# A change to a kernel

A Trainium2 kernel in raw Bass. Each change is traced through the code before it is run; then its result is given, and at the end why.

## The inputs

The reference program's inputs, by name, type and shape:

~~~text
L0_attn_x: float32 [8, 512, 128]
L0_attn_ln_g: float32 [128]
L0_attn_ln_b: float32 [128]
L0_attn_Wq: float32 [128, 128]
L0_attn_bq: float32 [128]
L0_attn_Wk: float32 [128, 128]
L0_attn_bk: float32 [128]
L0_attn_Wv: float32 [128, 128]
L0_attn_bv: float32 [128]
L0_attn_Wp: float32 [128, 128]
L0_attn_Wo: float32 [128, 128]
L0_attn_bo: float32 [128]
L0_attn_u_bias: float32 [16, 8]
L0_attn_v_bias: float32 [16, 8]
L0_ffn_rW: float32 [128, 8]
L0_ffn_rb: float32 [8]
L0_ffn_W1: float32 [8, 128, 512]
L0_ffn_b1: float32 [8, 512]
L0_ffn_W2: float32 [8, 512, 128]
L0_ffn_b2: float32 [8, 128]
L0_ffn_sW1: float32 [2, 128, 512]
L0_ffn_sb1: float32 [2, 512]
L0_ffn_sW2: float32 [2, 512, 128]
L0_ffn_sb2: float32 [2, 128]
L0_c: float32 [8, 128]
L0_wmod: float32 [128, 768]
L1_attn_Wq: float32 [128, 128]
L1_attn_Wk: float32 [128, 128]
L1_attn_Wv: float32 [128, 128]
L1_attn_Wo: float32 [128, 128]
L1_attn_lq1: float32 [8]
L1_attn_lk1: float32 [8]
L1_attn_lq2: float32 [8]
L1_attn_lk2: float32 [8]
L1_ffn_router_w: float32 [8, 128]
L1_ffn_router_b: float32 [8]
L1_ffn_w1: float32 [8, 128, 512]
L1_ffn_b1: float32 [8, 512]
L1_ffn_w2: float32 [8, 512, 128]
L1_ffn_b2: float32 [8, 128]
L1_ffn_gamma: float32 [128]
L1_ffn_beta: float32 [128]
L1_c: float32 [8, 128]
L1_wmod: float32 [128, 768]
~~~

## The kernel

This version passes the check below. Parts that the changes do not touch are left out, as marked.

~~~python
import math
from contextlib import ExitStack
import concourse.bass as bass
from concourse import mybir
F32 = mybir.dt.float32
BF16 = mybir.dt.bfloat16
ALU = mybir.AluOpType
ACT = mybir.ActivationFunctionType
AX_X = mybir.AxisListType.X
P = 128
B = 8
S = 512
D = 128
NB = S // P
HG = 4
GH = 4
DH = 8
NG = B * HG
# ... lines 19 to 38 left out
def build(nc, a, out):
    with ExitStack() as ctx:
        def sb(name, shape, dt=F32, scope=ctx):
            return scope.enter_context(nc.sbuf_tensor(name, shape, dt))
        def sem(name):
            return ctx.enter_context(nc.semaphore(name))
# ... lines 45 to 62 left out
        ident = sb("ident", [P, P])
# ... lines 64 to 101 left out
        pairs = [ctx.enter_context(nc.psum_tensor(f"pair{i}", [P, 2 * S], F32)) for i in range(3)]
        turn_bank = ctx.enter_context(nc.psum_tensor("turn", [P, S], F32))
        out_bank = ctx.enter_context(nc.psum_tensor("outsum", [P, S], F32))
        bank = [pairs[i // 2][:, (i % 2) * S:(i % 2 + 1) * S] for i in range(6)] + [turn_bank, out_bank]
# ... lines 106 to 130 left out
        const_loads = [(ident[:, :], a["c_ident"]), (masks_f[:, :], a["c_masks"]),
# ... lines 132 to 153 left out
        def setup_v(v):
# ... lines 155 to 158 left out
            vec_e.tensor_tensor(qu_bias[:, :], col["bq"], col["u"], ALU.add).then_inc(setup_dve, 1)
            vec_e.tensor_tensor(qv_bias[:, :], col["bq"], col["v"], ALU.add).then_inc(setup_dve, 1)
            vec_e.tensor_tensor(sh_bias[:, :], col["sb2a"], col["sb2b"], ALU.add).then_inc(setup_dve, 1)
            vec_e.tensor_copy(identb[:, :], ident[:, :]).then_inc(setup_dve, 1)
# ... lines 163 to 168 left out
            vec_e.tensor_scalar(silu_b[:, :], silu_a[:, :], 1.0, None, ALU.add).then_inc(setup_dve, 1)
# ... lines 170 to 179 left out
            for m in (CA, CB):
                vec_e.tensor_scalar(mod_sb[:, :, :, m], mod_sb[:, :, :, m], 1.0, None, ALU.add).then_inc(setup_dve, 1)
# ... lines 182 to 190 left out
            vec_e.scalar_tensor_tensor(out=gates, in0=g_t, scalar=-1.0, in1=g_s, op0=ALU.add,
# ... lines 192 to 195 left out
            for i in range(2):
                v.wait_ge(setup_dve, sat(S_DVE, f"lam_p{i + 1}"))
                vec_e.tensor_reduce(lam_t[:, i:i + 1], lam_t[:, 8 + i * DH:8 + (i + 1) * DH], AX_X,
                                    ALU.add).then_inc(setup_dve, 1)
# ... lines 200 to 202 left out
            vec_e.tensor_scalar(lam_t[:, 5:6], lam_t[:, 4:5], -LAMBDA_INIT, None, ALU.add).then_inc(setup_dve, 1)
# ... lines 204 to 260 left out
        prob = [sb(f"prob{i}", [P, S + P], F32, heads_scope) for i in range(4)]
        prob_t = [sb(f"prob_t{i}", [P, GH, NB, P], F32, heads_scope) for i in range(2)]
        neg_max = [sb(f"neg_max_h0_{i}", [P, NB * GH], F32, heads_scope) for i in range(2)]
        nm_sb = sb("nm_sb", [NB * GH, P], F32, heads_scope)
# ... lines 265 to 296 left out
        class Count:
            def __init__(self, name):
                self.sem, self.credit = sem(name), CREDIT
                counts.append(self)
            def at(self, value):
                return value + self.credit
        class Steps:
# ... lines 304 to 306 left out
            def at(self, step, b):
                return self.credit * (b + 1) + self.steps.index(step) + 1
        class Layernorm:
# ... lines 310 to 339 left out
            def affine(self, v, tag, b, dst, mul, add, dve_steps):
                v.wait_ge(dve_steps.sem, dve_steps.at(f"{tag}_norm", b))
                nc.vector.tensor_scalar(dst[:, :], self.normed[:, :], mul, add, ALU.mult, ALU.add).then_inc(dve_steps.sem, 1)
# ... lines 343 to 432 left out
        def proj_v(v):
# ... lines 434 to 444 left out
            def biases(b):
                v.wait_ge(p2_pe.sem, p2_pe.at("q", b))
                ve.tensor_scalar(qu[:, :], bank[0][:, :], qu_bias[:, :], SCALE, ALU.add, ALU.mult).then_inc(p2_dve.sem, 1)
                v.wait_ge(p2_pool.sem, p2_pool.at("qv_3", b - 1))
                ve.tensor_scalar(qv[:, :], bank[0][:, :], qv_bias[:, :], SCALE, ALU.add, ALU.mult).then_inc(p2_dve.sem, 1)
                v.wait_ge(p2_pe.sem, p2_pe.at("k", b))
                ve.tensor_scalar(kt[:, :], bank[1][:, :], col["bk"], None, ALU.add).then_inc(p2_dve.sem, 1)
# ... lines 452 to 495 left out
        def proj_pool(g):
# ... lines 497 to 506 left out
            nc.gpsimd.tensor_tensor(down_b2[:, :], down_b[:, :], down_b[:, :], ALU.add).then_inc(p_bias, 1)
# ... lines 508 to 515 left out
        def proj_a(act):
            def values(b):
# ... lines 518 to 521 left out
                for t in range(NB):
                    last = nc.scalar.copy(vx[:, :, t, :, 0:DH],
                                          bank[3][:, t * P:(t + 1) * P].rearrange("p (g h d) -> p g h d", g=HG, h=GH))
                last.then_inc(p2_act.sem, 1)
            def edges(b):
                act.wait_ge(edge_stored.sem, edge_stored.at(16 * b))
                act.wait_ge(p2_pe.sem, p2_pe.at("edge", b))
                nc.scalar.copy(edge[:, 0:S - 1], bank[5][:, 0:S - 1]).then_inc(p2_act.sem, 1)
            def body(adaln_of, norm_of, project_of):
                if norm_of is not None:
                    ln1.square(act, "b", norm_of, p1_dve, p1_act)
                if adaln_of is not None:
                    ln0.square(act, "a", adaln_of, p0_dve, p0_act)
                if norm_of is not None:
                    ln1.log(act, "b", norm_of, p1_pe, p1_act)
                if adaln_of is not None:
                    ln0.log(act, "a", adaln_of, p0_pe, p0_act)
                if norm_of is not None:
                    ln1.exp(act, "b", norm_of, p1_act)
                if adaln_of is not None:
                    ln0.exp(act, "a", adaln_of, p0_act)
                if project_of is not None:
                    values(project_of)
                    edges(project_of)
            act.wait_ge(p_init, 4)
            for t in range(PROJ_STAGES - 1):
                body(*elements(t, PROJ_STAGES))
            with act.Fori(PROJ_STAGES - 1, B) as t:
                body(*elements(t, PROJ_STAGES))
            for t in range(B, B + PROJ_STAGES - 1):
                body(*elements(t, PROJ_STAGES))
        def proj_t(pe):
            def turn(b):
                pe.wait_ge(x_loaded.sem, x_loaded.at(16 * (b + 1)))
                pe.wait_ge(p0_dve.sem, p0_dve.at("x_t", b - 1))
                for t in range(NB):
                    mm = nc.tensor.transpose(bank[4][:, t * P:(t + 1) * P], x_tok[:, t, :], ident[:, :])
                mm.then_inc(p0_pe.sem, 1)
            def mean_a(b):
                pe.wait_ge(p0_dve.sem, p0_dve.at("x_t", b))
                ln0.mean(xt, p0_pe)
            def mean_b(b):
                pe.wait_ge(p0_dve.sem, p0_dve.at("a_mod", b))
                ln1.mean(ht, p1_pe)
            def project_qk(b):
                pe.wait_ge(p1_dve.sem, p1_dve.at("b_mod", b))
                pe.wait_ge(p2_dve.sem, p2_dve.at("k", b - 1))
                nc.tensor.matmul(bank[0][:, :], w0[:, 0:P], xn[:, :], start=True, stop=True).then_inc(p2_pe.sem, 1)
                nc.tensor.matmul(bank[1][:, :], w0[:, P:2 * P], xn[:, :], start=True, stop=True).then_inc(p2_pe.sem, 1)
            def project_v(b):
                pe.wait_ge(p2_act.sem, p2_act.at("v_x", b - 1))
                nc.tensor.matmul(bank[2][:, :], w0[:, 2 * P:3 * P], xn[:, :], start=True, stop=True).then_inc(p2_pe.sem, 1)
                for t in range(NB):
                    nc.tensor.matmul(bank[3][:, t * P:(t + 1) * P], xn[:, t * P:(t + 1) * P], w0[:, 3 * P:4 * P],
                                     start=True, stop=False)
                    mm = nc.tensor.matmul(bank[3][:, t * P:(t + 1) * P], ones_row[:, :], rows[:, 0:P],
                                          start=False, stop=True)
                mm.then_inc(p2_pe.sem, 1)
            def edges(b):
                pe.wait_ge(p2_dve.sem, p2_dve.at("edge_prod", b))
                pe.wait_ge(p2_act.sem, p2_act.at("edge", b - 1))
                nc.tensor.matmul(bank[5][:, :], head_ones[:, :], edge_prod[:, :], start=True, stop=True
                                 ).then_inc(p2_pe.sem, 1)
            def body(adaln_of, norm_of, project_of):
                if adaln_of is not None:
                    turn(adaln_of)
                if norm_of is not None:
                    mean_b(norm_of)
                if adaln_of is not None:
                    mean_a(adaln_of)
                if project_of is not None:
                    project_qk(project_of)
                if norm_of is not None:
                    ln1.var(pe, "b", norm_of, p1_act, p1_pe)
                if adaln_of is not None:
                    ln0.var(pe, "a", adaln_of, p0_act, p0_pe)
                if project_of is not None:
                    project_v(project_of)
                    edges(project_of)
            pe.wait_ge(p_init, 4)
            for t in range(PROJ_STAGES - 1):
                body(*elements(t, PROJ_STAGES))
            with pe.Fori(PROJ_STAGES - 1, B) as t:
                body(*elements(t, PROJ_STAGES))
            for t in range(B, B + PROJ_STAGES - 1):
                body(*elements(t, PROJ_STAGES))
        def layer0_heads():
            tag = "h0_"
# ... lines 610 to 616 stand in the diff
            val_loaded = [Count(tag + f"val_loaded{i}") for i in range(2)]
            rot_ready, rot_used = Count(tag + "rot_ready"), Count(tag + "rot_used")
            a_steps = Count(tag + "a_steps")
# ... lines 620 to 626 stand in the diff
            heads_init = sem(tag + "heads_init")
            N_INIT = 12
            ring_of = {}
            for s in range(UNITS0):
                ring_of[len(ring_of)] = ("score", s)
                if s in ROT_SLOTS:
                    ring_of[len(ring_of)] = ("rot", ROT_SLOTS.index(s))
            place = {v: k for k, v in ring_of.items()}
            def g_of(r, par):
                return 2 * r + par
            def first(g):
                return isinstance(g, int) and g == 0
            def by_slot(g, t, lag):
                s = t - lag
                if s >= 0:
                    return g, s
                return (None, None) if first(g) else (g - 1, s + UNITS0)
            def load_pos(sp, g, par):
                load_q_stack(sp, qvs[par], one(qv_d, g), pos_loaded[par].sem)
                load_k_stack(sp, wps[par], one(ws_d, g % HG), pos_loaded[par].sem)
            def load_qk(sp, g, par):
                load_q_stack(sp, qs[par], one(qs_d, g), qk_loaded[par].sem)
                load_k_stack(sp, ks[par], one(ks_d, g), qk_loaded[par].sem)
            def load_val(sp, g, par):
                sp.dma_start(val[par][:, :, :, :].rearrange("p t h d -> p (t h d)"), one(vx_d, g)).then_inc(val_loaded[par].sem, 16)
# ... lines 652 to 658 stand in the diff
            def sp_group(sp, g, par, nxt):
                if nxt is not None:
                    gn, pn = nxt
                    sp.wait_ge(score_ready.sem, score_ready.at(UNITS0 * g + 1))
                    load_qk(sp, gn, pn)
                    if not (isinstance(gn, int) and gn + 1 >= NG):
                        sp.wait_ge(rot_ready.sem, rot_ready.at(GH * (g + 1)))
                        load_pos(sp, gn + 1, par)
                store(sp, g - 1)
                if nxt is not None:
                    sp.wait_ge(pv_done.sem, pv_done.at(NB * g))
                    load_val(sp, gn, pn)
            def sp_all(sp):
                sp.wait_ge(heads_init, N_INIT)
                load_pos(sp, 0, 0)
                load_qk(sp, 0, 0)
                load_pos(sp, 1, 1)
                load_val(sp, 0, 0)
                sp_group(sp, 0, 0, (1, 1))
                sp_group(sp, 1, 1, (2, 0))
                with sp.Fori(1, NG // 2 - 1) as r:
                    sp_group(sp, g_of(r, 0), 0, (g_of(r, 1), 1))
                    sp_group(sp, g_of(r, 1), 1, (g_of(r + 1, 0), 0))
                sp_group(sp, NG - 2, 0, (NG - 1, 1))
                sp_group(sp, NG - 1, 1, None)
                store(sp, NG - 1)
                sp.wait_ge(out_stored.sem, out_stored.at(16 * NG))
                sp.wait_ge(nm_stored.sem, nm_stored.at(16 * NG))
            def pair_free(pe, g, idx, rotates):
                at, group = idx - 3, g
                while True:
                    if at < 0:
                        at, group = at + RING, group - 1
                    kind, n = ring_of.get(at, (None, None))
                    if kind == "score" or (kind == "rot" and (rotates or group is not g)):
                        break
                    at -= 3
                if kind == "score":
                    pe.wait_ge(exp_done.sem, exp_done.at(UNITS0 * group + n + 1))
                else:
                    pe.wait_ge(rot_used.sem, rot_used.at(2 * (GH * (group + 1) + n) + 2))
            def pe_rotate(pe, n, r, par, h, pair):
                if h == 0:
                    pe.wait_ge(pos_loaded[par].sem, pos_loaded[par].at(2 * LOAD_DMAS * (r + 1)))
                for k in range(2):
                    mm = nc.tensor.matmul(pair[:, k * S:(k + 1) * S], wps[par][:, h, k * P:(k + 1) * P], qvs[par][:, h, :],
                                          start=True, stop=True)
                mm.then_inc(rot_ready.sem, 1)
            def turn_block(g, s, jb):
                ib, h = s // GH, s % GH
# ... lines 709 to 720 stand in the diff
                low, up = i0 + P, S - i0
                idx = place["score", s]
                pair = pairs[idx % 3]
                lo_ap, up_ap = pair[:, S - low:S], pair[:, S:S + up]
                if s == 0:
                    pe.wait_ge(qk_loaded[par].sem, qk_loaded[par].at(2 * LOAD_DMAS * (r + 1)))
                pair_free(pe, g, idx, rotates)
                if first(g) and s == 0:
                    pe.wait_ge(rot_used.sem, rot_used.at(2 * GH))
                q_blk = qs[par][0:KM, h, i0:i0 + P]
# ... lines 731 to 736 stand in the diff
                    pe.wait_ge(a_steps.sem, a_steps.at(3 * (GH * g + h) + 3))
                nc.tensor.matmul(lo_ap, hi_low, pe_hi[:, S:S + low], start=False, stop=False, skip_group_check=True)
                if gt is not None:
                    pe.wait_ge(diag_added.sem, diag_added.at(UNITS0 * gt + st + 1))
                    turn_free(pe, gt, st)
                    turn_block(gt, st, 0)
                nc.tensor.matmul(up_ap, hi_up, pe_hi[:, i0:S], start=False, stop=False, skip_group_check=True)
                if gt is not None:
                    turn_block(gt, st, 1)
                nc.tensor.matmul(lo_ap, hi_low, pe_lo[:, S:S + low], start=False, stop=False, skip_group_check=True)
                if gt is not None:
                    turn_block(gt, st, 2)
                nc.tensor.matmul(up_ap, hi_up, pe_lo[:, i0:S], start=False, stop=False, skip_group_check=True)
                if gt is not None:
                    turn_block(gt, st, 3).then_inc(turned.sem, 1)
                nc.tensor.matmul(lo_ap, lo_low, pe_hi[:, S:S + low], start=False, stop=False, skip_group_check=True)
                nc.tensor.matmul(up_ap, lo_up, pe_hi[:, i0:S], start=False, stop=False, skip_group_check=True)
                nc.tensor.matmul(pair[:, S - P:S], identb[:, :], mask_low, start=False, stop=True, skip_group_check=True)
                n_up = P + 1 if ib < NB - 1 else P
                nc.tensor.matmul(pair[:, S:S + n_up], identb[:, :], mask_up[:, 0:n_up], start=False, stop=True,
                                 skip_group_check=True).then_inc(score_ready.sem, 1)
            def pe_turn(pe, g, s):
                pe.wait_ge(diag_added.sem, diag_added.at(UNITS0 * g + s + 1))
                turn_free(pe, g, s)
# ... lines 761 to 773 stand in the diff
                for jb in range(NB):
                    for h in range(GH):
                        mm = nc.tensor.matmul(out_bank[32 * h:32 * h + 32, ib * P:(ib + 1) * P], val[par][:, jb, h, :],
                                              prob_t[ib % 2][:, h, jb, :], start=(jb == 0), stop=(jb == NB - 1),
                                              skip_group_check=True)
                mm.then_inc(pv_done.sem, 1)
            def pe_group(pe, g, r, par, nxt):
                for s in range(UNITS0):
                    pe_unit(pe, g, r, par, s, nxt is not None)
                    if s in ROT_SLOTS and nxt is not None:
                        h = ROT_SLOTS.index(s)
# ... lines 785 to 792 stand in the diff
                        pe_pv(pe, g, r, par, s // GH - 1)
            def pe_all(pe):
                for h in range(GH):
                    if h == 3:
                        pe.wait_ge(rot_used.sem, rot_used.at(2))
                    pe_rotate(pe, 0, 0, 0, h, pairs[h % 3])
                pe_group(pe, 0, 0, 0, (1, 0, 1))
                pe_group(pe, 1, 0, 1, (2, 1, 0))
                with pe.Fori(1, NG // 2 - 1) as r:
                    pe_group(pe, g_of(r, 0), r, 0, (g_of(r, 1), r, 1))
                    pe_group(pe, g_of(r, 1), r, 1, (g_of(r + 1, 0), r + 1, 0))
                pe_group(pe, NG - 2, NG // 2 - 1, 0, (NG - 1, NG // 2 - 1, 1))
# ... lines 805 to 811 stand in the diff
                    if k == 0:
                        v.wait_ge(a_steps.sem, a_steps.at(3 * (GH * n + h - 2) + 2))
                        v.wait_ge(rot_ready.sem, rot_ready.at(GH * n + h + 1))
                    nc.vector.tensor_tensor(dst[h % 2][:, :], pair[:, k * S:(k + 1) * S], table[:, :],
                                            ALU.mult).then_inc(rot_used.sem, 1)
            def dve_max(v, g, par, s):
                ib = s // GH
# ... lines 819 to 848 stand in the diff
                        h = ROT_SLOTS.index(t)
                        dve_rotation(v, nxt, h, pairs[place["rot", h] % 3])
            def dve_all(v):
                for i in range(2):
                    nc.vector.memset(qs[i][:, :, :], 0.0).then_inc(heads_init, 1)
                    nc.vector.memset(ks[i][:, :, :], 0.0).then_inc(heads_init, 1)
                    nc.vector.memset(a_hi[i][:, :, S:AW], 0.0).then_inc(heads_init, 1)
                    nc.vector.memset(a_lo[i][:, :, S:AW], 0.0).then_inc(heads_init, 1)
                for h in range(GH):
                    dve_rotation(v, 0, h, pairs[h % 3])
                dve_group(v, 0, 0, 1)
                dve_group(v, 1, 1, 2)
                with v.Fori(1, NG // 2 - 1) as r:
                    dve_group(v, g_of(r, 0), 0, g_of(r, 1))
# ... lines 863 to 870 stand in the diff
                if k == 0:
                    g.wait_ge(rot_used.sem, rot_used.at(2 * (GH * n + h) + 2))
                    nc.gpsimd.tensor_tensor(a_full[h % 2][:, :], rot_c[h % 2][:, :], rot_s[h % 2][:, :],
                                            ALU.add).then_inc(a_steps.sem, 1)
                if k == 1:
                    if h == 0:
                        g.wait_ge(score_ready.sem, score_ready.at(UNITS0 * (n - 1) + 1))
                    nc.gpsimd.tensor_tensor(a_hi[par][:, h, 0:S], rot_c[h % 2][:, :], rot_s[h % 2][:, :],
                                            ALU.add).then_inc(a_steps.sem, 1)
                if k == 2:
                    g.wait_ge(a_steps.sem, a_steps.at(step + 2))
# ... lines 882 to 894 stand in the diff
                    nc.gpsimd.memset(qvs[i][:, :, :], 0.0).then_inc(heads_init, 1)
                    nc.gpsimd.memset(wps[i][:, :, :], 0.0).then_inc(heads_init, 1)
                g.wait_ge(heads_init, N_INIT)
                for h in range(GH):
                    for k in range(3):
                        pool_step(g, 0, 0, h, k)
                pool_group(g, 0, (1, 1))
                pool_group(g, 1, (2, 0))
                with g.Fori(1, NG // 2 - 1) as r:
                    pool_group(g, g_of(r, 0), (g_of(r, 1), 1))
                    pool_group(g, g_of(r, 1), (g_of(r + 1, 0), 0))
                pool_group(g, NG - 2, (NG - 1, 1))
                pool_group(g, NG - 1, None)
            def act_exp(act, g, par, s):
# ... lines 909 to 926 stand in the diff
                act_group(act, 0, 0)
                act_group(act, 1, 1)
# ... lines 929 to 935 stand in the diff
        def fsb(name, shape, dt=F32):
            return sb(name, shape, dt, ffn_scope)
        num, den = fsb("num", [P, S]), fsb("den", [P, S])
        negm = fsb("negm", [P, S])
        edge_in, v_next = fsb("edge_in", [P, S]), fsb("v_next", [P, S])
        new_max = fsb("new_max", [P, S])
        arg, wgt = fsb("arg", [P, 2, S]), fsb("wgt", [P, 2, S])
        head = fsb("head", [P, S])
        x1, x1_kept, x2 = fsb("x1", [P, S]), fsb("x1_kept", [P, S]), fsb("x2", [P, S])
        h_hi, h_lo = fsb("h_hi", [P, S], BF16), fsb("h_lo", [P, S], BF16)
        modn, mod_kept = fsb("modn", [P, 6]), fsb("mod_kept", [P, 6])
        logits = fsb("logits", [P, NB, NE])
        top = fsb("top", [P, NB])
        cmp_gt, cmp_eq = fsb("cmp_gt", [P, NB, NE, NE]), fsb("cmp_eq", [P, NB, NE, NE])
        rank, raw = fsb("rank", [P, NB, NE]), fsb("raw", [P, NB, NE])
        raw_sum = fsb("raw_sum", [P, NB])
        w_tok = fsb("w_tok", [P, NB, NE])
        w_t, w_kept = fsb("w_t", [NE, S]), fsb("w_kept", [NE, S])
        w_all = fsb("w_all", [P, NE, S])
        hid = [fsb(f"hid{i}", [P, HC, S]) for i in range(2)]
        hid_hi = [fsb(f"hid_hi{i}", [P, HC, S], BF16) for i in range(2)]
        hid_lo = [fsb(f"hid_lo{i}", [P, HC, S], BF16) for i in range(2)]
        term = [fsb(f"term{i}", [P, S]) for i in range(2)]
        moe = fsb("moe", [P, S])
        vx1 = fsb("vx1", [P, HG, NB, GH, 32])
        ffn_scope.close()
        w_d = dram("w_d", [B, NE, S])
        EXPERTS = [NE + i for i in range(NSH)] + list(range(NE))
        NX = len(EXPERTS)
        f_init = sem("f_init")
        merge_loaded, mod0_loaded, mod1_loaded = Count("merge_loaded"), Count("mod0_loaded"), Count("mod1_loaded")
        w_sent, w_spread = Count("w_sent"), Count("w_spread")
        x2_stored, v1_stored = Count("x2_stored"), Count("v1_stored")
        q1_stored, k1_stored = Count("q1_stored"), Count("k1_stored")
        up_ready = Count("up_ready")
        gelu_done = Count("gelu_done")
        gelu_hi_done = Count("gelu_hi_done")
        hid_lo_done = Count("hid_lo_done")
        down_done = Count("down_done")
        weighted = Count("weighted")
        summed = Count("summed")
        f1_dve = Steps("f1_dve", "new_max", "arg_a", "arg_b", "n_a", "v_b", "n_sum", "d_rec", "head", "attn", "x1",
                       "c_center", "c_norm", "c_mod", "logits", "top", "below", "gt", "eq", "tie", "cmp", "rank", "sel",
                       "raw", "raw_sum", "raw_rec", "w_tok", "h_hi", "h_lo", "w_t", "keep_x1", "keep_mod", "keep_w")
        f1_act = Steps("f1_act", "w_a", "w_b", "c_square", "c_log", "c_rstd", "r_exp")
        f1_pe = Steps("f1_pe", "attn", "c_mean", "c_var", "router", "w_t")
        f1_pool = Steps("f1_pool", "d_a", "d_sum")
        f2_dve = Steps("f2_dve", "shared", "x2")
        f3_dve = Steps("f3_dve", "d_center", "d_norm", "d_mod", "q", "k", *(f"q_{i}" for i in SPLIT))
        f3_act = Steps("f3_act", "d_square", "d_log", "d_rstd", "v_x")
        f3_pe = Steps("f3_pe", "d_mean", "d_var", "q", "k", "v_x")
        f3_pool = Steps("f3_pool", *(f"k_{i}" for i in SPLIT))
        q1, k1, h2 = qu, kt, xn
        merge_dmas = 16 * (5 + HG)
        def three_stages(eng, stage1, stage2, both):
            stage1(0)
            both(0, 1, None)
            with eng.Fori(1, B - 1) as b:
                both(b, b + 1, b - 1)
            both(B - 1, None, B - 2)
            stage2(B - 1)
        def ffn_sp(sp):
            def loads(b):
                sp.wait_ge(f1_dve.sem, f1_dve.at("x1", b - 1))
                og = groups(o_d, b)
                sp.dma_start(num[:, :], og[:, 0:DH]).then_inc(merge_loaded.sem, 16)
                sp.dma_start(den[:, :], og[:, DH:2 * DH]).then_inc(merge_loaded.sem, 16)
                for hg in range(HG):
                    sp.dma_start(negm[32 * hg:32 * hg + 32, :], groups(nm_d, b)[hg].unsqueeze(0).broadcast_to([DH, GH, S])
                                 ).then_inc(merge_loaded.sem, 16)
                sp.dma_start(edge_in[:, :], one(ed_d, b)).then_inc(merge_loaded.sem, 16)
                sp.dma_start(v_next[:, 0:S - 1], one(vt_d, b)[:, 1:S]).then_inc(merge_loaded.sem, 16)
                sp.dma_start(xt[:, :], one(xt_d, b)).then_inc(merge_loaded.sem, 16)
                sp.wait_ge(f1_dve.sem, f1_dve.at("keep_mod", b - 1))
                sp.dma_start(modv[:, :], one(mod_d[0], b)).then_inc(mod0_loaded.sem, 16)
            def send_weights(b):
                sp.wait_ge(f1_dve.sem, f1_dve.at("w_t", b))
                sp.dma_start(one(w_d, b), w_t[:, :]).then_inc(w_sent.sem, 16)
            def spread_weights(b):
                sp.wait_ge(w_sent.sem, w_sent.at(16 * (b + 1)))
# ... lines 1016 to 1052 left out
        def ffn_v(v):
# ... lines 1054 to 1062 left out
            def merged(b):
# ... lines 1064 to 1067 left out
                ve.tensor_tensor(num[:, :], num[:, :], head[:, :], ALU.add).then_inc(f1_dve.sem, 1)
# ... lines 1069 to 1072 left out
            def residual1(b):
                v.wait_ge(f1_pe.sem, f1_pe.at("attn", b))
                v.wait_ge(mod0_loaded.sem, mod0_loaded.at(16 * (b + 1)))
                ve.tensor_scalar(new_max[:, :], bank[6][:, :], col["bo"], modv[:, GA:GA + 1], ALU.add,
                                 ALU.mult).then_inc(f1_dve.sem, 1)
                v.wait_ge(f1_dve.sem, f1_dve.at("attn", b))
                ve.tensor_tensor(x1[:, :], xt[:, :], new_max[:, :], ALU.add).then_inc(f1_dve.sem, 1)
# ... lines 1080 to 1082 left out
            def router(b):
# ... lines 1084 to 1100 left out
                ve.tensor_tensor(gt_v, gt_v, eq_v, ALU.add).then_inc(f1_dve.sem, 1)
                v.wait_ge(f1_dve.sem, f1_dve.at("cmp", b))
                ve.tensor_reduce(rank[:, :, :], cmp_gt[:, :, :, :], AX_X, ALU.add).then_inc(f1_dve.sem, 1)
# ... lines 1104 to 1109 left out
                ve.tensor_reduce(raw_sum[:, :], w_tok[:, :, :], AX_X, ALU.add).then_inc(f1_dve.sem, 1)
# ... lines 1111 to 1137 left out
            def shared(b):
# ... lines 1139 to 1141 left out
                ve.tensor_scalar(moe[:, :], bank[4][:, :], sh_bias[:, :], 1.0 / NSH, ALU.add, ALU.mult).then_inc(f2_dve.sem, 1)
# ... lines 1143 to 1149 left out
            def residual2(b):
                v.wait_ge(summed.sem, summed.at(NE * (b + 1)))
                v.wait_ge(x2_stored.sem, x2_stored.at(16 * b))
                ve.scalar_tensor_tensor(out=x2[:, :], in0=moe[:, :], scalar=mod_kept[:, GB:GB + 1], in1=x1_kept[:, :],
                                        op0=ALU.mult, op1=ALU.add).then_inc(f2_dve.sem, 1)
# ... lines 1155 to 1226 left out
        def ffn_pool(g):
            def den_merge(b):
# ... lines 1229 to 1231 left out
                nc.gpsimd.tensor_tensor(den[:, :], den[:, :], wgt[:, 1, :], ALU.add).then_inc(f1_pool.sem, 1)
            def add(b, i):
# ... lines 1234 to 1237 left out
                nc.gpsimd.tensor_tensor(moe[:, :], moe[:, :], term[i % 2][:, :], ALU.add).then_inc(summed.sem, 1)
# ... lines 1239 to 1242 left out
            def both(b, ahead, behind):
                for i in range(NX):
                    if i == 2 and ahead is not None:
                        den_merge(ahead)
                    if i > NSH:
                        add(b, i - 1)
                    if i == 5 and behind is not None:
                        split_k(behind)
                add(b, NX - 1)
            three_stages(g, den_merge, split_k, both)
        def ffn_a(act):
# ... lines 1254 to 1268 left out
            def values(b):
                act.wait_ge(f3_pe.sem, f3_pe.at("v_x", b))
                act.wait_ge(v1_stored.sem, v1_stored.at(16 * b))
                for t in range(NB):
                    src = bank[7][:, t * P:(t + 1) * P].rearrange("p (g h d) -> p g h d", g=HG, h=2)
                    for x in range(2):
                        last_copy = nc.scalar.copy(vx1[:, :, t, x:GH:2, 0:2 * DH], src)
# ... lines 1276 to 1304 left out
        def ffn_t(pe):
# ... lines 1306 to 1349 left out
            def turn_weights(b):
                pe.wait_ge(f1_dve.sem, f1_dve.at("w_tok", b))
                for t in range(NB):
                    mm = nc.tensor.transpose(bank[6][0:NE, t * P:(t + 1) * P], w_tok[:, t, :], ident[:, :])
# ... lines 1354 to 1443 left out
        def h1_sp(sp):
# ... lines 1445 to 1448 left out
            def group(g, k, r):
# ... lines 1450 to 1457 left out
            with sp.Fori(0, NG // H1_BUFS - 1) as r:
                for k in range(H1_BUFS):
                    group(H1_BUFS * r + k, k, r)
            for k in range(H1_BUFS):
                group(NG - H1_BUFS + k, k, NG // H1_BUFS - 1)
            sp.wait_ge(h1_stored.sem, h1_stored.at(16 * NG))
        def h1_t(pe):
            def max_unit(n, k, r, m):
                h, ib = m // NB, m % NB
# ... lines 1467 to 1470 left out
                i0, w = ib * P, (ib + 1) * P
                nc.tensor.matmul(dst[:, 0:w], q_h1[k][0:KM, h, i0:w], k_h1[k][0:KM, h, 0:w], start=True, stop=False,
                                 skip_group_check=True)
                nc.tensor.matmul(dst[:, i0:w], identb[:, :], mask_low, start=False, stop=True,
                                 skip_group_check=True).then_inc(h1_max_ready.sem, 1)
            def turn_maxima(n):
                pe.wait_ge(h1_padded.sem, h1_padded.at(n + 1))
                pe.wait_ge(h1_negated.sem, h1_negated.at(n))
                for ib in range(NB):
                    mm = nc.tensor.matmul(bank[6][:, ib * P:(ib + 1) * P], max_pad1[:, ib, :], identb[:, :],
# ... lines 1481 to 1502 left out
            def group(g, k, r, first=False):
                ahead = following(g, k, r)
                m = 0
                for s in range(UNITS):
# ... lines 1507 to 1511 left out
                    if s == 1 and not first:
# ... lines 1513 to 1521 left out
            for k in range(H1_BUFS):
                group(k, k, 0, first=(k == 0))
            with pe.Fori(1, NG // H1_BUFS - 1) as r:
                for k in range(H1_BUFS):
                    group(H1_BUFS * r + k, k, r)
            r = NG // H1_BUFS - 1
            for k in range(H1_BUFS):
                group(H1_BUFS * r + k, k, r)
            values(NG - 1, H1_BUFS - 1, NB - 1)
        def h1_v(v):
            ve = nc.vector
            def row_maxima(n, h):
                for ib in range(NB):
                    m = h * NB + ib
                    v.wait_ge(h1_max_ready.sem, h1_max_ready.at(UNITS * n + m + 1))
                    ve.tensor_reduce(row_max1[:, h, ib:ib + 1], bank[EXP_BANKS + m % MAX_BANKS][:, 0:(ib + 1) * P], AX_X,
# ... lines 1538 to 1553 left out
            def group(g, k, r, first=False):
# ... lines 1555 to 1557 left out
                if not first:
# ... lines 1559 to 1575 left out
            for k in range(H1_BUFS):
                group(k, k, 0, first=(k == 0))
            with v.Fori(1, NG // H1_BUFS - 1) as r:
                for k in range(H1_BUFS):
                    group(H1_BUFS * r + k, k, r)
            r = NG // H1_BUFS - 1
            for k in range(H1_BUFS):
                group(H1_BUFS * r + k, k, r)
# ... lines 1584 to 1661 left out
        def tail_v(v):
# ... lines 1663 to 1666 left out
            def merge(b):
# ... lines 1668 to 1675 left out
                ve.scalar_tensor_tensor(out=diff[:, :], in0=num2[1][:, :], scalar=lam_cols[:, 1:2], in1=num2[0][:, :],
                                        op0=ALU.mult, op1=ALU.add).then_inc(t0_dve.sem, 1)
# ... lines 1678 to 1685 left out
            def residual3(b):
# ... lines 1687 to 1690 left out
                ve.scalar_tensor_tensor(out=x3[:, :], in0=bank[6][:, :], scalar=modt[:, GA:GA + 1], in1=xt[:, :],
                                        op0=ALU.mult, op1=ALU.add).then_inc(t2_dve.sem, 1)
# ... lines 1693 to 1700 left out
            def expert(b):
                v.wait_ge(t3_pe.sem, t3_pe.at("down", b))
                ve.scalar_tensor_tensor(out=ffn_out[:, :], in0=bank[7][:, :], scalar=col["l1_b2"], in1=h3[:, :],
                                        op0=ALU.add, op1=ALU.add).then_inc(t3_dve.sem, 1)
# ... lines 1705 to 1707 left out
            def residual4(b):
# ... lines 1709 to 1712 left out
                ve.scalar_tensor_tensor(out=x4[:, :], in0=final[:, :], scalar=modt_out[:, GB:GB + 1],
                                        in1=x3_late[:, :], op0=ALU.mult, op1=ALU.add).then_inc(t4_dve.sem, 1)
# ... lines 1715 to 1749 left out
        def tail_a(act):
# ... lines 1751 to 1754 left out
            def output(b):
                act.wait_ge(t5_pe.sem, t5_pe.at("out", b))
                act.wait_ge(out_done.sem, out_done.at(16 * b))
                nc.scalar.copy(out_tok[:, :, :].rearrange("p t d -> p (t d)"), bank[5][:, :]).then_inc(t5_act.sem, 1)
# ... lines 1759 to 1792 left out
        def tail_t(pe):
# ... lines 1794 to 1813 left out
            def turn(b):
                pe.wait_ge(t4_dve.sem, t4_dve.at("x4", b))
                pe.wait_ge(t5_act.sem, t5_act.at("out", b - 1))
                for t in range(NB):
                    mm = nc.tensor.transpose(bank[5][:, t * P:(t + 1) * P], x4[:, t * P:(t + 1) * P], ident[:, :])
# ... lines 1819 to 1912 left out
def shape_constants():
# ... lines 1914 to 1929 left out
    group, head = i // 32, i % GH
    e = np.arange(NE)
    return {
        "c_ident": np.eye(P, dtype=f32), "c_masks": masks.astype(f32),
        "c_mean": np.full((P, P), 1.0 / D, f32),
        "c_headones": ((group[:, None] == group) & (head[:, None] == head)).astype(f32),
# ... lines 1936 to 1983 left out
~~~

## The check

Each version is built for the chip and then run in the instruction-level simulator with its race detector on. The run must end, and the outputs must be finite and agree with the reference within bounds. A version can fail by a data race, a semaphore race, a deadlock, NaN or inf, wrong values, a read of memory that it has not written, or a refusal by the build. The simulator fills memory that was never written with NaN and refuses most reads of bytes that still belong to an earlier tile.

## Change 1, to the kernel above

~~~diff
--- before.py
+++ after.py
@@ -610,7 +610,7 @@
             UNITS0 = NB * GH
             LAG = 3
             ROT_SLOTS = (2, 5, 8, 11)
-            TURNS = UNITS0 + 1
+            NM_SLOT = 2
             RING = 21
             pos_loaded = [Count(tag + f"pos_loaded{i}") for i in range(2)]
             qk_loaded = [Count(tag + f"qk_loaded{i}") for i in range(2)]
@@ -620,7 +620,8 @@
             score_ready, max_done = Count(tag + "score_ready"), Count(tag + "max_done")
             exp_done, diag_added = Count(tag + "exp_done"), Count(tag + "diag_added")
             turned = Count(tag + "turned")
-            kept_a, kept_v = Count(tag + "kept_a"), Count(tag + "kept_v")
+            kept = Count(tag + "kept")
+            nm_turned, nm_copied = Count(tag + "nm_turned"), Count(tag + "nm_copied")
             pv_done = Count(tag + "pv_done")
             out_copied, out_stored = Count(tag + "out_copied"), Count(tag + "out_stored")
             nm_stored = Count(tag + "nm_stored")
@@ -652,7 +653,7 @@
             def store(sp, g):
                 if isinstance(g, int) and g < 0:
                     return
-                sp.wait_ge(kept_v.sem, kept_v.at((NB + 1) * (g + 1)))
+                sp.wait_ge(nm_copied.sem, nm_copied.at(g + 1))
                 sp.dma_start(one(nm_d, g).rearrange("h (b p) -> b h p", p=P), nm_sb[:, :]).then_inc(nm_stored.sem, 16)
                 sp.wait_ge(out_copied.sem, out_copied.at(g + 1))
                 sp.dma_start(one(o_d, g).rearrange("r h n -> h r n"), out_sb[:, :]).then_inc(out_stored.sem, 16)
@@ -709,12 +710,7 @@
                 c0 = jb * P if jb <= ib else (jb + 1) * P
                 return nc.tensor.transpose(turn_bank[:, jb * P:(jb + 1) * P], prob[s % 4][:, c0:c0 + P], ident[:, :])
             def turn_free(pe, g, s):
-                if s == 0:
-                    pe.wait_ge(kept_v.sem, kept_v.at((NB + 1) * g))
-                elif s % GH == 0:
-                    pe.wait_ge(kept_v.sem, kept_v.at((NB + 1) * g + s // GH))
-                else:
-                    pe.wait_ge(kept_a.sem, kept_a.at((GH - 1) * NB * g + (GH - 1) * (s // GH) + s % GH))
+                pe.wait_ge(kept.sem, kept.at(UNITS0 * g + s))
             def pe_unit(pe, g, r, par, s, rotates):
                 ib, h = s // GH, s % GH
                 i0 = ib * P
@@ -731,6 +727,8 @@
                 hi_low, lo_low = a_hi[par][:, h, i0:i0 + P], a_lo[par][:, h, i0:i0 + P]
                 hi_up, lo_up = a_hi[par][:, h, i0 + 1:i0 + P + 1], a_lo[par][:, h, i0 + 1:i0 + P + 1]
                 gt, st = by_slot(g, s, LAG)
+                if s == NM_SLOT and not first(g):
+                    pe_turn_max(pe, g - 1, 1 - par, pair)
                 nc.tensor.matmul(lo_ap, q_blk, ks[par][0:KM, h, 0:low], start=True, stop=False, skip_group_check=True)
                 nc.tensor.matmul(up_ap, q_blk, ks[par][0:KM, h, i0:S], start=True, stop=False, skip_group_check=True)
                 if ib == 0:
@@ -761,13 +759,11 @@
                 for jb in range(NB):
                     mm = turn_block(g, s, jb)
                 mm.then_inc(turned.sem, 1)
-            def pe_turn_max(pe, g, par):
+            def pe_turn_max(pe, g, par, pair):
                 pe.wait_ge(max_done.sem, max_done.at(UNITS0 * (g + 1)))
-                pe.wait_ge(kept_v.sem, kept_v.at((NB + 1) * g + NB))
-                nc.tensor.transpose(turn_bank[0:UNITS0, 0:P], neg_max[par][:, :], ident[:, :]).then_inc(turned.sem, 1)
+                nc.tensor.transpose(pair[0:UNITS0, 0:P], neg_max[par][:, :], ident[:, :]).then_inc(nm_turned.sem, 1)
             def pe_pv(pe, g, r, par, ib):
-                pe.wait_ge(kept_a.sem, kept_a.at((GH - 1) * (NB * g + ib + 1)))
-                pe.wait_ge(kept_v.sem, kept_v.at((NB + 1) * g + ib + 1))
+                pe.wait_ge(kept.sem, kept.at(UNITS0 * g + GH * (ib + 1)))
                 if ib == 0:
                     pe.wait_ge(val_loaded[par].sem, val_loaded[par].at(16 * (r + 1)))
                     pe.wait_ge(out_copied.sem, out_copied.at(g))
@@ -785,8 +781,6 @@
                         idx = place["rot", h]
                         pair_free(pe, g, idx, True)
                         pe_rotate(pe, *nxt, h, pairs[idx % 3])
-                    if s == LAG - 1 and not first(g):
-                        pe_turn_max(pe, g - 1, 1 - par)
                     if s == LAG and not first(g):
                         pe_pv(pe, g - 1, r - 1 if par == 0 else r, 1 - par, NB - 1)
                     if s % GH == LAG and s > GH:
@@ -805,7 +799,8 @@
                 pe_group(pe, NG - 1, NG // 2 - 1, 1, None)
                 for s in range(UNITS0 - LAG, UNITS0):
                     pe_turn(pe, NG - 1, s)
-                pe_turn_max(pe, NG - 1, 1)
+                pe.wait_ge(exp_done.sem, exp_done.at(UNITS0 * NG))
+                pe_turn_max(pe, NG - 1, 1, pairs[0])
                 pe_pv(pe, NG - 1, NG // 2 - 1, 1, NB - 1)
             def dve_rotation(v, n, h, pair):
                 for k, (dst, table) in enumerate(((rot_c, rot_cos), (rot_s, rot_sin))):
@@ -819,30 +814,31 @@
                 pair = pairs[place["score", s] % 3]
                 v.wait_ge(score_ready.sem, score_ready.at(UNITS0 * g + s + 1))
                 if s == 0 and not (isinstance(g, int) and g < 2):
-                    v.wait_ge(turned.sem, turned.at(TURNS * (g - 1)))
+                    v.wait_ge(nm_turned.sem, nm_turned.at(g - 1))
                 nc.vector.tensor_reduce(neg_max[par][:, s:s + 1], pair[:, S - (ib + 1) * P:2 * S - ib * P], AX_X,
                                         ALU.max, negate=True).then_inc(max_done.sem, 1)
-            def dve_keep(v, g, s):
-                ib, h = s // GH, s % GH
-                v.wait_ge(turned.sem, turned.at(TURNS * g + s + 1))
-                v.wait_ge(pv_done.sem, pv_done.at(NB * g + ib - 1))
-                nc.vector.tensor_copy(prob_t[ib % 2][:, h].rearrange("p b n -> p (b n)"), turn_bank[:, :]).then_inc(kept_v.sem, 1)
-            def dve_keep_max(v, g):
-                v.wait_ge(turned.sem, turned.at(TURNS * (g + 1)))
+            def dve_diag(v, g, s):
+                i0 = (s // GH) * P
+                v.wait_ge(exp_done.sem, exp_done.at(UNITS0 * g + s + 1))
+                nc.vector.tensor_tensor(prob[s % 4][:, i0:i0 + P], prob[s % 4][:, i0:i0 + P],
+                                        prob[s % 4][:, i0 + P:i0 + 2 * P], ALU.add).then_inc(diag_added.sem, 1)
+            def dve_keep_max(v, g, pair):
+                v.wait_ge(nm_turned.sem, nm_turned.at(g + 1))
                 v.wait_ge(nm_stored.sem, nm_stored.at(16 * g))
-                nc.vector.tensor_copy(nm_sb[:, :], turn_bank[0:UNITS0, 0:P]).then_inc(kept_v.sem, 1)
+                nc.vector.tensor_copy(nm_sb[:, :], pair[0:UNITS0, 0:P]).then_inc(nm_copied.sem, 1)
             def dve_out(v, g):
                 v.wait_ge(pv_done.sem, pv_done.at(NB * (g + 1)))
                 v.wait_ge(out_stored.sem, out_stored.at(16 * g))
                 nc.vector.tensor_copy(out_sb[:, :], out_bank[:, :]).then_inc(out_copied.sem, 1)
             def dve_group(v, g, par, nxt):
                 for t in range(UNITS0):
-                    gt, st = by_slot(g, t, LAG)
-                    if gt is not None and st % GH == GH - 1:
-                        dve_keep(v, gt, st)
-                    if t == LAG and not first(g):
-                        dve_keep_max(v, g - 1)
+                    if t == NM_SLOT and not first(g):
+                        v.wait_ge(score_ready.sem, score_ready.at(UNITS0 * g + t + 1))
+                        dve_keep_max(v, g - 1, pairs[place["score", t] % 3])
                     dve_max(v, g, par, t)
+                    gd, sd = by_slot(g, t, 1)
+                    if gd is not None:
+                        dve_diag(v, gd, sd)
                     if t == LAG + 1 and not first(g):
                         dve_out(v, g - 1)
                     if t in ROT_SLOTS and nxt is not None:
@@ -863,8 +859,8 @@
                     dve_group(v, g_of(r, 1), 1, g_of(r + 1, 0))
                 dve_group(v, NG - 2, 0, NG - 1)
                 dve_group(v, NG - 1, 1, None)
-                dve_keep(v, NG - 1, UNITS0 - 1)
-                dve_keep_max(v, NG - 1)
+                dve_diag(v, NG - 1, UNITS0 - 1)
+                dve_keep_max(v, NG - 1, pairs[0])
                 dve_out(v, NG - 1)
             def pool_step(g, n, par, h, k):
                 step = 3 * (GH * n + h)
@@ -882,13 +878,8 @@
                     nc.gpsimd.tensor_tensor(a_lo[par][:, h, 0:S], a_full[h % 2][:, :], a_hi[par][:, h, 0:S],
                                             ALU.subtract).then_inc(a_steps.sem, 1)
             def pool_group(g, group, nxt):
-                for t in range(UNITS0):
-                    i0 = (t // GH) * P
-                    g.wait_ge(exp_done.sem, exp_done.at(UNITS0 * group + t + 1))
-                    nc.gpsimd.tensor_tensor(prob[t % 4][:, i0:i0 + P], prob[t % 4][:, i0:i0 + P],
-                                            prob[t % 4][:, i0 + P:i0 + 2 * P], ALU.add).then_inc(diag_added.sem, 1)
-                    step = t - ROT_SLOTS[0] - 1
-                    if nxt is not None and 0 <= step < 3 * GH:
+                if nxt is not None:
+                    for step in range(3 * GH):
                         pool_step(g, *nxt, step // 3, step % 3)
             def pool_all(g):
                 for i in range(2):
@@ -909,18 +900,18 @@
                 ib = s // GH
                 pair = pairs[place["score", s] % 3]
                 act.wait_ge(max_done.sem, max_done.at(UNITS0 * g + s + 1))
-                act.wait_ge(turned.sem, turned.at(TURNS * g + s - (3 if s >= 4 else 4)))
+                act.wait_ge(turned.sem, turned.at(UNITS0 * g + s - 3))
                 nc.scalar.activation(prob[s % 4][:, :], pair[:, S - (ib + 1) * P:2 * S - ib * P], ACT.Exp,
                                      bias=neg_max[par][:, s:s + 1]).then_inc(exp_done.sem, 1)
             def act_keep(act, g, s):
                 ib, h = s // GH, s % GH
-                act.wait_ge(turned.sem, turned.at(TURNS * g + s + 1))
+                act.wait_ge(turned.sem, turned.at(UNITS0 * g + s + 1))
                 act.wait_ge(pv_done.sem, pv_done.at(NB * g + ib - 1))
-                nc.scalar.copy(prob_t[ib % 2][:, h].rearrange("p b n -> p (b n)"), turn_bank[:, :]).then_inc(kept_a.sem, 1)
+                nc.scalar.copy(prob_t[ib % 2][:, h].rearrange("p b n -> p (b n)"), turn_bank[:, :]).then_inc(kept.sem, 1)
             def act_group(act, g, par):
                 for t in range(UNITS0):
                     gt, st = by_slot(g, t, LAG)
-                    if gt is not None and st % GH != GH - 1:
+                    if gt is not None:
                         act_keep(act, gt, st)
                     act_exp(act, g, par, t)
             def act_all(act):
@@ -929,7 +920,7 @@
                 with act.Fori(1, NG // 2) as r:
                     act_group(act, g_of(r, 0), 0)
                     act_group(act, g_of(r, 1), 1)
-                for s in range(UNITS0 - LAG, UNITS0 - 1):
+                for s in range(UNITS0 - LAG, UNITS0):
                     act_keep(act, NG - 1, s)
             return sp_all, pe_all, dve_all, pool_all, act_all
         ffn_scope = ExitStack()
~~~

### Trace

**Step 1. Hunks.**
- `TURNS` goes and `NM_SLOT = 2` comes.
- `kept_a`/`kept_v` merge into `kept`; `nm_turned` and `nm_copied` are new.
- `store` waits on `nm_copied`.
- `turn_free` becomes one wait on `kept`.
- `pe_unit` at s == 2 transposes `neg_max` of the previous group into the score pair, columns 0:128, instead of into `turn_bank`.
- `pe_turn_max` takes `pair`, and `pe_pv` waits on `kept`. The call after slot 2 goes; the tail uses `pairs[0]` after an `exp_done` wait.
- DVE loses `dve_keep`, gains `dve_diag`, and reads the maxima from the pair.
- Pool loses the diagonal add; only `pool_step` remains.
- ACT copies every turned unit, and its `turned` counts use 16 per group.

**Step 2. Names and producers.** Apart from the credit of each `Count`, `kept` is incremented only by `act_keep`, `diag_added` only by DVE, `turned` only by PE's unit turns, `nm_turned` only by `pe_turn_max`, and `nm_copied` only by `dve_keep_max`. Beyond the credit each count has one incrementing engine, so no wait for more than the credit can be met by a different engine's increment alone. No printed line still uses `TURNS`, `kept_a` or `kept_v`. Net semaphores rise by one; the total of the file is not printed.

**Step 3. Ring.** Places are s0..s2 = 0..2, r0 = 3, s3..s5 = 4..6, r1 = 7, s6..s8 = 8..10, r2 = 11, s9..s11 = 12..14, r3 = 15, s12..s15 = 16..19. Slot 2 has idx 2, so both `pair` in PE and `pairs[place["score", t] % 3]` in DVE are `pairs[2]`. For s = 2, `pair_free` goes to at = -1 → 20 (empty) → 17, which is s13 of g-1, and waits `exp_done` 16(g-1)+14. That closes the earlier readers of the pair before the new transpose.

**Step 4. Does the score destroy the maxima?** At s = 2, ib = 0 and low = 128, so `lo_ap` is columns 384:512 and `up_ap` is 512:1024. The maxima occupy columns 0:128 of the first bank, partitions 0:16. The first matmul there has `start=True`, which clears written bits across that bank. The Trainium skill's PSUM page says such a clear affects bits, not data, and that bytes not written keep their data and stay readable. The masks write 384:512 and 512 onward, so the maxima survive. In the other direction, the fp32 transpose sets bits, but the `start=True` matmul follows it on PE and clears them before any accumulation. This is sound.

**Step 5. Bank conflict on that bank?** PE writes it until the last matmul of unit 2, which increments `score_ready`. DVE executes `v.wait_ge(score_ready.sem, score_ready.at(UNITS0 * g + t + 1))` before `dve_keep_max`, so the read follows all PE writes. ACT's exp(2) reads the same bank after `max_done` 16g+3, whose `dve_max` follows the maxima copy on DVE. The skill calls VectorE a strict FIFO whose next op does not start before the pipe is empty, with an exception only for unheld overlaps. Could the copy overlap the reduction's finish? Both start in quadrant 0 of PSUM and the copy comes first in the stream; the increment belongs to the later, far longer op (640 columns against 128). The next PE writer, unit 4 (idx 5 → 2), waits for exp(2). The order holds through that chain.

**Step 6. `neg_max` lifetime.** `pe_turn_max(g-1)` waits `max_done` 16g, all sixteen columns. `dve_max` at s = 0 and g ≥ 2 waits `nm_turned.at(g - 1)`, meaning groups 0..g-2 are transposed; exactly g-2 shares the buffer. ACT's bias reads of g-2 are also past: `score_ready` 16g+1 requires unit 0, which waits for exp(14) of g-1. Closed for groups 0 and 1 too, since each has a fresh buffer.

**Step 7. `nm_sb`.** The copy for g-1 waits `nm_stored` 16(g-1), the stores of 0..g-2. `store(sp, g - 1)` waits `nm_copied.at(g)`, reached at slot 2 of group g. Then it waits `out_copied` g, reached at slot 4. The store of g-2 was issued in `sp_group` g-1, which needs nothing of group g's slot 2. No cycle.

**Step 8. Prob buffers.** exp(s) writes `prob[s % 4]`; diag(s) waits `exp_done` 16g+s+1; turn(s) waits `diag_added` 16g+s+1; exp(s+4) waits `turned` 16g+s+1, from `at(UNITS0*g + s - 3)` with s+4 inserted. Exact. The diagonal add has two SBUF fp32 inputs of one tile starting at partition 0, so it is legal on DVE and has no quadrant mismatch.

**Step 9. Turn bank and `prob_t`.** turn(s) waits `kept` 16g+s, all earlier copies. `act_keep(s)` waits `turned` 16g+s+1. For ib it waits `pv_done` 4g+ib-1: at ib = 2 that is 4g+1, so pv(0) has released the slot. `pe_pv` waits `kept` 16g+4(ib+1), exactly the four heads. At ib = 3 it waits 16g+16, met at ACT slot 2 of the next group.

**Step 10. Deadlock over a group boundary.** PE unit 2 of g waits `max_done` 16g (DVE slot 15 of g-1), then `diag_added` 16g. DVE does diag(15) at slot 0 of g after `dve_max(0)`, needing exp(15) at ACT slot 15, preceded by keep(12), whose turn is in PE unit 15. It also waits `kept` 16g-1: keep(14) at ACT slot 1, whose turn is in PE unit 1. All precede unit 2, so `score_ready` 16g+3 arrives, and DVE leaves its slot 2 wait. Does that wait hold back something unit 2 needs? What it needs from DVE, diag(15), `max_done` 16g and `dve_max(0)` included, comes before that wait.

**Step 11. A middle trip.** Unit 6 (idx 8 → 5) waits exp(4) and diag(3). diag(3) runs at DVE slot 4, after `dve_max(4)`. exp(4) needs keep(1), turned in unit 4. Rotation 1 follows unit 5 and waits at(4), s3. DVE rotation at slot 5 waits `rot_ready` after unit 5, and unit 6 needs nothing past it. Unit 8 (idx 10 → 7) needs rotation 1, done at slot 5. No cycle.

**Step 12. Pool without the exp waits.** `pool_step` still waits `rot_used` for its inputs, `score_ready` 16(n-1)+1 before overwriting `a_hi[par]`, which PE last read in n-2, and `a_steps` `step + 2` before the subtraction. That last wait covers every earlier step, so `a_full[h % 2]` of h is read before h+2 overwrites it. DVE waits `a_steps` before rewriting `rot_c`. The removed exp waits guarded only the removed prob add.

**Step 13. Tail.** After turns 13..15, PE waits all 512 `exp_done` counts, so `pairs[0]` (last s14) is free. DVE runs diag(15), waits `nm_turned` 32, then reads. `act_all` now keeps 13, 14 and 15, giving `kept` 512 for the last `pe_pv`, which writes only `out_bank`. `sp` waits both final stores.

**Step 14. Weighing.** Nothing followed to a failure. The riskiest access is DVE's read of the maxima from the bank that receives a score; the `score_ready` wait before `dve_keep_max` closes it, and non-overlapping columns preserve the data. The remaining doubt is the unprinted semaphore total and the same-engine order in step 5. Forecast: the version should pass.

Verdict before the run: it passes the check (chance of passing: 88 in 100).

### Result

The version passed the check. It also gave the right result on a Trainium2 chip.

## Why change 1 passed

A near version failed with a data race:

~~~text
PsumBankConflict: PSUM bank conflict (core 0): DVE READ(pair2) and the earlier PE WRITE(pair2) both use PSUM bank 4, partitions 0-31, and nothing orders them: the earlier instruction is PE instruction #481 and engine DVE is only synchronized with PE instructions through #478.
Prior Instruction I-1633 :  PE Matmult wait:S[h0_a_steps]>=37 out=[dt.float32@pair2_set+384:[[1024, 128], [1, 128]]] in=[dt.bfloat16@pe_hi_set+512:[[1024, 128], [1, 128]], dt.bfloat16@a_hi1_set+1028:[[2056, 128], [1, 128]]] start_tensor_calc=False stop_tensor_calc=False tile_size=(128, 128) tile_position=(0, 0) 
[cut]
~~~

From that version to this one:

~~~diff
--- before.py
+++ after.py
@@ -834,4 +834,5 @@
                 for t in range(UNITS0):
                     if t == NM_SLOT and not first(g):
+                        v.wait_ge(score_ready.sem, score_ready.at(UNITS0 * g + t + 1))
                         dve_keep_max(v, g - 1, pairs[place["score", t] % 3])
                     dve_max(v, g, par, t)
~~~

The risky place is slot 2 of each group after the first. `pe_turn_max` writes the previous group's maxima into `pair[0:UNITS0, 0:P]`, and PE then writes unit 2's score into columns 384 to 1023 of the same pair. Columns 0 to 127 and 384 to 511 share one bank, and `start=True` there clears bits, not data (the Trainium skill's PSUM page), so the maxima survive. The bank is still busy, though: the wait on `nm_turned` orders DVE only after the transpose.

The near version lacked `v.wait_ge(score_ready.sem, score_ready.at(UNITS0 * g + t + 1))`. Its message names a DVE read of `pair2`, bank 4, against PE #481, a matmul into `pair2` column 384 reading `a_hi1`, while DVE had synchronised only through #478. The code puts two `ks` matmuls between the transpose and the `hi_low` one, so #478 is likely the transpose and the DVE read the copy in `dve_keep_max`.

With the wait, unit 2's last matmul precedes the copy. `dve_max` follows on DVE, exp(2) waits for `max_done`, and the next PE user of the pair, unit 4, waits for exp(2). The deciding rule, one bank and quadrant for one engine at a time, is on the PSUM page and in the message.

The trace in hindsight. The forecast was right. Steps 4 and 5 decided it: disjoint columns keep the maxima, and the `score_ready` wait keeps DVE off the bank until unit 2 is written. Recounted: ring places, `pair_free` at 16(g-1)+14 and the tail counts 32 and 512 all hold. Two doubts stayed open in step 14. The unprinted semaphore total is settled by the build. The order of the copy and the reduction on DVE was accepted by the simulator, and the chip run gave the right result.

To carry over. When a result is parked in spare columns of a PSUM bank that the producing engine goes on writing, check that the reader waits for the last write to that bank and quadrant that does not itself wait for the read, not just for the write that produced its bytes.
